# A change to a kernel

A Trainium2 kernel in Tile. Each change is traced through the code before it is run; then its result is given, and at the end why.

## The reference

~~~python
import numpy as np
import jax
import jax.numpy as jnp
def _softmax(x, axis=-1):
    return jax.nn.softmax(x, axis=axis)
def _gelu(x):
    return jax.nn.gelu(x, approximate=True)
def _silu(x):
    return jax.nn.silu(x)
def _sigmoid(x):
    return jax.nn.sigmoid(x)
def _layernorm(x, axis=-1, eps=1e-05):
    m = jnp.mean(x, axis=axis, keepdims=True)
    v = jnp.var(x, axis=axis, keepdims=True)
    return (x - m) / jnp.sqrt(v + eps)
def _scatter_add(tgt, idx, src, axis=0):
    return tgt.at[idx].add(src)
def _segment_sum(src, seg, n):
    return jax.ops.segment_sum(src, seg, n)
kernel_name = 'mk_gnn_ffn_d1_gnn_r8_36d904'
def setup_inputs(seed: int=0):
    np.random.seed(seed)
    _w = jnp.asarray
    def _rec_inputs():
        import jax
        import jax.numpy as jnp
        _gk = jax.random.key(seed)
        x = -0.0002117 + 1 * jax.random.normal(jax.random.fold_in(_gk, 1), (1250, 512), jnp.float32)
        src = jax.random.randint(jax.random.fold_in(_gk, 2), (40000,), 0, 1250, jnp.int32)
        dst = jax.random.randint(jax.random.fold_in(_gk, 3), (40000,), 0, 1250, jnp.int32)
        _o = jnp.argsort(dst, stable=True)
        src = src[_o]
        dst = dst[_o]
        return (x, src, dst)
    x, src, dst = _rec_inputs()
    def _L0_gnn_setup():
        import jax, jax.numpy as jnp
        import numpy as np
        N_NODES = 6250
        N_EDGES = 50000
        IN_DIM = 512
        OUT_DIM = 512
        key = jax.random.key(seed)
        k1, k2, k3, k4 = jax.random.split(key, 4)
        x = jax.random.normal(k1, (N_NODES, IN_DIM), dtype=jnp.float32)
        edge_index = jax.random.randint(k2, (2, N_EDGES), 0, N_NODES, dtype=jnp.int64)
        W = jax.random.normal(k3, (OUT_DIM, IN_DIM), dtype=jnp.float32) / np.sqrt(IN_DIM)
        b = jax.random.normal(k4, (OUT_DIM,), dtype=jnp.float32) * 0.01
        return {'x': x, 'edge_index': edge_index, 'W': W, 'b': b}
    _L0_gnn_all = _L0_gnn_setup()
    _L0_gnn_in = {k: v for k, v in _L0_gnn_all.items() if k in ('W', 'b')}
    del _L0_gnn_all
    def _L0_ffn_setup():
        import jax, jax.numpy as jnp
        import numpy as np
        B, T, D = (4, 1024, 512)
        E, F, CAP = (8, 256, 512)
        key = jax.random.key(seed)
        ks = jax.random.split(key, 6)
        s = 0.02
        return {'x': jax.random.normal(ks[0], (B, T, D), dtype=jnp.float32), 'Wr': jax.random.normal(ks[1], (D, E), dtype=jnp.float32) * s, 'W1': jax.random.normal(ks[2], (E, D, F), dtype=jnp.float32) * s, 'b1': jax.random.normal(ks[3], (E, F), dtype=jnp.float32) * s, 'W2': jax.random.normal(ks[4], (E, F, D), dtype=jnp.float32) * s, 'b2': jax.random.normal(ks[5], (E, D), dtype=jnp.float32) * s}
    _L0_ffn_all = _L0_ffn_setup()
    _L0_ffn_in = {k: v for k, v in _L0_ffn_all.items() if k in ('Wr', 'W1', 'b1', 'W2', 'b2')}
    del _L0_ffn_all
    return {'x': x, 'src': src, 'dst': dst, 'L0_gnn_W': _L0_gnn_in['W'], 'L0_gnn_b': _L0_gnn_in['b'], 'L0_ffn_Wr': _L0_ffn_in['Wr'], 'L0_ffn_W1': _L0_ffn_in['W1'], 'L0_ffn_b1': _L0_ffn_in['b1'], 'L0_ffn_W2': _L0_ffn_in['W2'], 'L0_ffn_b2': _L0_ffn_in['b2']}
def reference(x, src, dst, L0_gnn_W, L0_gnn_b, L0_ffn_Wr, L0_ffn_W1, L0_ffn_b1, L0_ffn_W2, L0_ffn_b2):
    import jax
    import jax.numpy as jnp
    def _L0_gnn_ref(x, edge_index, W, b):
        import jax, jax.numpy as jnp
        import numpy as np
        N_NODES = 6250
        N_EDGES = 50000
        IN_DIM = 512
        OUT_DIM = 512
        n = x.shape[0]
        loops = jnp.arange(n, dtype=edge_index.dtype)
        row = jnp.concatenate([edge_index[0], loops])
        col = jnp.concatenate([edge_index[1], loops])
        deg = jax.ops.segment_sum(jnp.ones(row.shape[0], dtype=x.dtype), row, num_segments=n)
        dis = jax.lax.rsqrt(deg)
        norm = dis[row] * dis[col]
        h = x @ W.T + b
        out = jax.ops.segment_sum(norm[:, None] * h[row], col, num_segments=n)
        return jax.nn.relu(out)
    def _L0_ffn_ref(x, Wr, W1, b1, W2, b2):
        import jax, jax.numpy as jnp
        import numpy as np
        B, T, D = (4, 1024, 512)
        E, F, CAP = (8, 256, 512)
        Bb, Tt, Dd = x.shape
        N = Bb * Tt
        C = min(CAP, N)
        x_flat = x.reshape(N, Dd)
        logits = x_flat @ Wr
        probs = jax.nn.softmax(logits, axis=0)
        vals, idx = jax.lax.top_k(probs.T, C)
        selected = x_flat[idx]
        h = jax.nn.gelu(jnp.einsum('ecd,edf->ecf', selected, W1) + b1[:, None, :], approximate=False)
        out_e = jnp.einsum('ecf,efd->ecd', h, W2) + b2[:, None, :]
        weighted = vals[..., None] * out_e
        output = jnp.zeros_like(x_flat).at[idx.reshape(-1)].add(weighted.reshape(-1, Dd))
        return output.reshape(Bb, Tt, Dd)
    edge_index = jnp.stack([src, dst])
    x = x + _L0_gnn_ref(_layernorm(x, axis=-1), edge_index, L0_gnn_W, L0_gnn_b)
    x = x + _L0_ffn_ref(_layernorm(x, axis=-1)[None], L0_ffn_Wr, L0_ffn_W1, L0_ffn_b1, L0_ffn_W2, L0_ffn_b2)[0]
    return x
_drawn_inputs = setup_inputs
def setup_inputs(seed=0):
    import zlib
    import numpy as np
    out = dict(_drawn_inputs(seed))
    spreads = {}
    factors = {'L0_gnn_b': 8.0,
     'L0_ffn_Wr': 8.0,
     'L0_ffn_W1': 8.0,
     'L0_ffn_b1': 52.506,
     'L0_ffn_W2': 8.0,
     'L0_ffn_b2': 64.0}
    for name, (base, spread) in spreads.items():
        noise = np.random.default_rng([zlib.crc32(name.encode()), seed]).standard_normal(out[name].shape)
        drawn = base * np.exp(spread * noise) if base else spread * noise
        out[name] = jnp.asarray(drawn.astype(out[name].dtype))
    for name, factor in factors.items():
        out[name] = (out[name] * factor).astype(out[name].dtype)
    return out
~~~

## The kernel

This version passes the check below. Parts that the changes do not touch are left out, as marked.

~~~python
from contextlib import ExitStack
import concourse.bass as bass
import concourse.tile as tile
from concourse import mybir
from concourse._compat import with_exitstack
F32 = mybir.dt.float32
F32R = mybir.dt.float32r
F16 = mybir.dt.float16
BF16 = mybir.dt.bfloat16
I32 = mybir.dt.int32
AF = mybir.ActivationFunctionType
ALU = mybir.AluOpType
AX = mybir.AxisListType
PSUM = bass.MemoryType.PSUM
DRAM = bass.MemoryType.DRAM
P = 128
EPS = 1e-5
CAP = 512
# ... lines 19 to 21 left out
BANK = 48
# ... lines 23 to 34 left out
def gnn_expert_choice_kernel(
    ctx: ExitStack,
    tc: tile.TileContext,
    x: bass.AP,
    dst: bass.AP,
    edges: bass.AP,
    gwT: bass.AP,
# ... lines 42 to 47 stand in the diff
    out: bass.AP,
):
    nc = tc.nc
    N, D = x.shape
    (NE,) = dst.shape
    E, F, _ = w2.shape
    NT = -(-N // P)
    NP = NT * P
    KD = D // P
    FJ = F // P
# ... lines 58 to 62 left out
    EC = NE // (ER * ECH)
    assert NSEG <= NG * P and NE == ER * ECH * EC and D == KD * P
    const = ctx.enter_context(tc.tile_pool(name="const", bufs=1))
    X = const.tile([P, NT, D], F32, name="X")
    xt = [X[:, t] for t in range(NT)]
# ... lines 68 to 70 left out
    ident = const.tile([P, P], F32, name="ident")
    id16 = const.tile([P, P], F16, name="id16")
    ones16 = const.tile([P, P], F16, name="ones16")
    eps = const.tile([P, 1], F32, name="eps")
    found = const.tile([P, NG], F32, name="found")
    dis = const.tile([P, NT], F32, name="dis")
    bad = const.tile([P, 1], I32, name="bad")
    deg = const.tile([P, NT], F32, name="deg")
# ... lines 79 to 91 stand in the diff
        nc.vector.bn_aggr(mv, stats)
        rstd = pool.tile([P, 1], F32, tag="rstd", name=f"rstd_{name}")
        nc.scalar.activation(rstd, mv[:, 1:2], AF.Sqrt, bias=eps)
        nc.vector.reciprocal(rstd, rstd)
        nc.vector.tensor_scalar(y, src_tile, mv[:, 0:1], rstd, op0=ALU.subtract, op1=ALU.mult)
# ... lines 97 to 100 left out
    p1 = tc.alloc_tile_pool(name="p1", bufs=1, side="right")
    work = tc.alloc_tile_pool(name="work", bufs=2, side="right")
    p2 = tc.alloc_tile_pool(name="p2", bufs=1, side="right")
    hot = tc.alloc_tile_pool(name="hot", bufs=3, side="right")
    psA = tc.alloc_tile_pool(name="psA", bufs=4, space=PSUM)
    psT = tc.alloc_tile_pool(name="psT", bufs=2, space=PSUM)
    psH = tc.alloc_tile_pool(name="psH", bufs=1, space=PSUM)
# ... lines 108 to 159 left out
    nc.vector.tensor_scalar(ident, diag, 0.0, None, op0=ALU.is_equal)
    nc.vector.tensor_scalar(id16, diag, 0.0, None, op0=ALU.is_equal)
# ... lines 162 to 166 left out
        pw = psH.tile([P, D], F32, tag="ph", name=f"pw{g}")
# ... lines 168 to 171 left out
        less = p2.tile([P, EC], F16, tag="less", name=f"less{g}")
# ... lines 173 to 203 left out
        nc.vector.scalar_tensor_tensor(k, hi, float(SEG), d, op0=ALU.mult, op1=ALU.add)
# ... lines 205 to 221 left out
    def check_found():
# ... lines 223 to 225 left out
        nc.tensor.matmul(pf, ones16, f16, start=True, stop=True)
        tot = work.tile([P, 1], F32, tag="tot", name="tot")
        nc.vector.tensor_reduce(tot, pf, AX.X, ALU.add)
        nc.vector.tensor_scalar(bad, tot, float(NE), None, op0=ALU.not_equal)
# ... lines 230 to 240 left out
    ADDED = ((6, 16),)
# ... lines 242 to 244 left out
    def degree(i, t):
        b0, b1 = ADDED[i]
        junk = work.tile([P, (b1 - b0) * BANK], BF16, tag="junk", name=f"junk{i}_{t}")
        nc.scalar.activation(
            junk, A[:, t, b0 * BANK : b1 * BANK].bitcast(F32), AF.Copy,
            accum_out=degp[:, i, t : t + 1],
# ... lines 251 to 267 left out
    def bank_mm(b):
        pa = psA.tile([P, NT, BANK], F32, tag="pa", name=f"cnt{b}")
# ... lines 270 to 293 left out
        return d0, n, pa
    def bank_out(d0, n, pa):
        nc.scalar.copy(A[:, :, d0 : d0 + n], pa[:, :, :n])
    gwh = p1.tile([P, KD, D], F32R, name="gwh")
# ... lines 298 to 318 stand in the diff
        nc.scalar.activation(y, xt[t], AF.Copy, accum_out=s[:, 0:1])
        nc.scalar.activation(s[:, 1:2], s[:, 0:1], AF.Copy, scale=-1.0 / D)
        nc.scalar.activation(y, xt[t], AF.Square, bias=s[:, 1:2], accum_out=s[:, 2:3])
        nc.scalar.activation(s[:, 2:3], s[:, 2:3], AF.Sqrt, bias=eps, scale=1.0 / D)
# ... lines 323 to 329 left out
        nc.scalar.activation(y, xt[t], AF.Identity, bias=s[:, 2:3], scale=s[:, 3:4])
        yt[t] = y
    def ln_bn(t):
        st = work.tile([P, 6], F32, tag="stats", name=f"st{t}")
# ... lines 334 to 344 left out
    def ln_dve(ts):
        st, mv, rs = {}, {}, {}
        for t in ts:
            st[t] = work.tile([P, 6], F32, tag="stats", name=f"st{t}")
# ... lines 349 to 378 left out
    def h_mm(t):
        ph = psH.tile([P, D], F32, tag="ph", name=f"ph{t}")
# ... lines 381 to 384 left out
        nc.tensor.matmul(ph, u, v, start=False, stop=True)
        phs[t] = ph
    def h_out(t):
        nc.scalar.copy(h[t], phs.pop(t))
    nc.sync.dma_start(gb2, gb[None, :].to_broadcast([BR, D]))
    load_x(nc.gpsimd, 2, 2)
    for k in range(KD):
# ... lines 392 to 404 stand in the diff
    nc.gpsimd.tensor_add(alone, alone, node)
    groups = [(s, s + SPG) for s in range(0, 12 * SPG, SPG)]
    s = 12 * SPG
    while s < NSEG:
        groups.append((s, min(NSEG, s + SPB)))
# ... lines 410 to 460 left out
    rt = tc.alloc_tile_pool(name="rt", bufs=1, side="right")
    wk = tc.alloc_tile_pool(name="wk", bufs=2, side="right")
    wp = tc.alloc_tile_pool(name="wp", bufs=1, side="right")
    zpool = tc.alloc_tile_pool(name="zp", bufs=1, side="right")
    rp = tc.alloc_tile_pool(name="rp", bufs=1, side="right")
    psP = ctx.enter_context(tc.tile_pool(name="psP", bufs=2, space=PSUM))
    psZ = ctx.enter_context(tc.tile_pool(name="psZ", bufs=2, space=PSUM))
    psU = ctx.enter_context(tc.tile_pool(name="psU", bufs=2, space=PSUM))
    psM = ctx.enter_context(tc.tile_pool(name="psM", bufs=2, space=PSUM))
    zh = zpool.tile([P, KD, NP], F32R, name="zh")
    zl = zpool.tile([P, KD, NP], F32R, name="zl")
    WN = KD * F
# ... lines 473 to 476 left out
    ws = {}
    def split_w(pool, e, raw, lo):
        wh = pool.tile([P, 2, WN], F32R, tag="wh", bufs=1, name=f"wh{e}")
        wl = pool.tile([P, 2, WN], F32R, tag="wl", bufs=1, name=f"wl{e}")
        for i in range(2):
            nc.scalar.copy(wh[:, i], raw[:, i])
            lo.tensor_sub(wl[:, i], raw[:, i], wh[:, i].bitcast(F32))
        ws[e] = tuple(
            (w[:, 0].rearrange("p (k f) -> p k f", k=KD), w[:, 1].rearrange("p (j d) -> p j d", j=FJ))
            for w in (wh, wl)
# ... lines 487 to 492 stand in the diff
    nc.sync.dma_start(b1_sb, b1T)
    R = P // E
    wrh = rt.tile([P, KD, E, R], F32R, name="wrh")
    wrl = rt.tile([P, KD, E, R], F32R, name="wrl")
# ... lines 497 to 501 left out
    jj = rt.tile([P, 4], I32, name="jj")
# ... lines 503 to 507 left out
    LEAST, MOST = 2.0**-31, 2.0 - 2.0**-23
    jt = rt.tile([P, len(SHIFTS)], I32, name="jt")
# ... lines 510 to 524 stand in the diff
    b4 = rt.tile([P, D], F32R, name="b4")
    nc.gpsimd.tensor_copy(b4, b4r)
    for b in (1, 3):
        q = slice(b * P // 4, (b + 1) * P // 4)
        nc.gpsimd.tensor_sub(b4[q], b4r[q], b4[q].bitcast(F32))
    v = rt.tile([P, NP], F32, name="v")
# ... lines 531 to 539 stand in the diff
        nc.vector.tensor_add(xt[i], xt[i], r)
        z = zlate[i] if i in zlate else wk.tile([P, D], F32, tag="z", bufs=2, name=f"z{i}")
        normalize(wk, z, xt[i], f"b{i}")
        n = min(P, N - i * P)
        nc.sync.dma_start(out[i * P : i * P + n, :], xt[i][:n])
        nc.sync.dma_start(zd[i * P : (i + 1) * P, :], z)
        return z
    def features(i, z):
        pz = psZ.tile([P, KD, P], F32, tag="pz", name=f"pz{i}")
# ... lines 549 to 553 left out
    def logits(g):
        n0, n = TOK[g]
        pl = psM.tile([P, 512], F32, tag="pm", name=f"pl{g}")
# ... lines 557 to 570 left out
    def slow():
        EW, UN = NE // ER, 8
        sl = tc.alloc_tile_pool(name="sl", bufs=1, side="right")
# ... lines 574 to 587 left out
        def clear(ps):
            nc.tensor.matmul(ps, none, ion[:, : ps.shape[1]], start=True, stop=False, skip_group_check=True)
        pd = psM.tile([P, 512], F32, tag="pm", name="pd")
        clear(pd[:, :NT])
        with tc.For_i(0, EW, UN) as i:
            c = sl.tile([ER, 2, UN], F32, tag="c", bufs=2, name="cd")
            nc.vector.tensor_copy(c, part[:, :2, bass.ds(i, UN)])
            for u in range(UN):
                sh = sl.tile([ER, P], F16, tag="sh", name="shd")
                nc.vector.tensor_scalar(sh, ion[:, :P], c[:, 0, u : u + 1], None, op0=ALU.is_equal)
                th = sl.tile([ER, NT], F16, tag="th", bufs=2, name="thd")
                nc.vector.tensor_scalar(th, ion[:, :NT], c[:, 1, u : u + 1], None, op0=ALU.is_equal)
                nc.tensor.matmul(pd[:, :NT], sh, th, start=False, stop=False, skip_group_check=True)
        ratio = sl.tile([P, NT], F32, name="ratio")
# ... lines 602 to 607 stand in the diff
            nc.vector.tensor_add(u, hh[t].bitcast(F32), hl[t].bitcast(F32))
            nc.vector.tensor_scalar(u, u, ratio[:, t : t + 1], None, op0=ALU.mult)
            nc.scalar.copy(hh[t], u)
            nc.vector.tensor_sub(hl[t], u, hh[t].bitcast(F32))
        for i in range(NT):
# ... lines 613 to 620 left out
            acc.append(psZ.tile([P, 512], F32, tag="pz", name=f"acc{i}_2"))
# ... lines 622 to 641 left out
            pa = psP.tile([P, D], F32, tag="pa", name=f"ps{i}") if i < NT - 1 else last
            for t0 in range(0, NT, 4):
                n = min(4, NT - t0)
                cnt = acc[t0 // 4].rearrange("p (t d) -> p t d", d=P)[:, :n]
# ... lines 646 to 649 left out
                for t in range(n):
                    for m, (a, u) in enumerate(((ah, hh), (ah, hl), (al, hh), (al, hl))):
                        nc.tensor.matmul(
                            pa, a[:, t], u[t0 + t], start=t0 + t + m == 0, stop=t0 + t == NT - 1 and m == 3
                        )
            if i < NT - 1:
                after(i, finish(i, pa))
# ... lines 657 to 662 stand in the diff
                nc.tensor.matmul(pas[i], a, hh[t], start=t == 0, stop=False)
                nc.tensor.matmul(pas[i], a, hl[t], start=False, stop=t == NT - 1)
        with tc.manual_schedule():
# ... lines 666 to 669 left out
            for i in range(2, NT):
                pas.append(psP.tile([P, D], F32, tag="pa", name=f"pa{i}") if i < NT - 1 else last)
# ... lines 672 to 682 left out
    last = psU.tile([P, D], F32, tag="pu", name="last")
    with tc.If(nc.values_load(bad[0:1, 0:1]) > 0) as c:
        slow()
    with c.Else():
        fast()
# ... lines 688 to 694 stand in the diff
    def fetch(e, i):
        raws[e, i] = r = me.tile([P, WN], F32, tag=f"raw{i}", bufs=1, name=f"raw{e}_{i}")
        load_w(nc.sync, r, e, i)
    for i in range(2):
# ... lines 699 to 711 stand in the diff
        f = slice(j * P, (j + 1) * P)
        for m, (w, z) in enumerate(((w1h, a), (w1l, a), (w1h, b))):
            for k in range(KD):
                nc.tensor.matmul(pu[:, :n], w[:, k, f], z[:, k], start=m + k == 0, stop=m == 2 and k == KD - 1)
                yield n
        return pu
    def down(e, a, b, po, js=range(FJ)):
        (_, w2h), (_, w2l) = ws[e]
        for j in js:
            for m, (u, w) in enumerate(((a, w2h), (a, w2l), (b, w2h))):
                nc.tensor.matmul(po, u[:, j], w[:, j], start=m + j == 0, stop=m == 2 and j == FJ - 1)
                yield D
    def activate(e, j, pu, n, h, l, lo, name):
        hf = wk.tile([P, 512], F32, tag="r", name=f"hf{name}")
# ... lines 726 to 749 stand in the diff
    nc.gpsimd.memset(prob[:, N:], 0.0)
    def fill(us):
        cols = us * 2400
        while cols > 0:
            n = next(filler, None)
            if n is None:
                return
            cols -= n
    def run(g, n=None):
        while n != 0:
            try:
                next(g)
            except StopIteration as end:
# ... lines 763 to 775 stand in the diff
        if e + 1 < E:
            fetch(e + 1, i)
        if i == 1:
            ws[e] = tuple(
                (w[:, 0].rearrange("p (k f) -> p k f", k=KD), w[:, 1].rearrange("p (j d) -> p j d", j=FJ))
                for w in (wh, wl)
            )
    n0, n = TOK[2]
    pl = psM.tile([P, 512], F32, tag="pm", name="pl2")
    zts, pzs = {}, {}
    i0, i1 = NT - 2, NT - 1
    def last_turn(i):
        pzs[i] = psZ.tile([P, KD, P], F32, tag="pz", name=f"pz{i}")
# ... lines 789 to 806 left out
    for i in (i0, i1):
        zts[i] = wk.tile([P, KD, P], F32, tag="z", bufs=2, name=f"zt{i}")
    last_turn(i0)
    nc.vector.tensor_copy(zts[i0], pzs[i0])
# ... lines 811 to 818 stand in the diff
    nc.vector.tensor_copy(zts[i1][:, KD // 2 :], pzs[i1][:, KD // 2 :])
    fill(0.3)
# ... lines 821 to 828 stand in the diff
    unit = re.tile([P, 1], I32, name="unit")
# ... lines 830 to 838 stand in the diff
        pt = psZ.tile([P, 4, P], F32, tag="pz", name=f"pt{t0}")
# ... lines 840 to 859 stand in the diff
            if s == WHOLE - 1:
                nc.vector.tensor_scalar(unit, c, 0x7F800000, None, op0=ALU.bitwise_and)
            if s == WHOLE:
                nc.vector.tensor_scalar(units, scales, unit.bitcast(F32), None, op0=ALU.mult)
            nc.vector.scalar_tensor_tensor(d, pj[:, 0:1], float(1 << sh), mark, op0=ALU.mult, op1=ALU.add)
        else:
            u = s - WHOLE - 1
            m = c.bitcast(F32)
# ... lines 868 to 874 stand in the diff
            )
        c = d
        if s == 0:
# ... lines 878 to 899 stand in the diff
    fill(0.4)
    def before(v, name):
        pr = psM.tile([P, 512], F32, tag="pm", name=name)
        pv = pr[:, : E * NT].rearrange("p (e t) -> p e t", e=E)
# ... lines 904 to 919 left out
    fill(0.8)
    left = re.tile([P, E], F32, name="left")
    nc.vector.tensor_scalar(left, pg[:, :E], -1.0, float(CAP), op0=ALU.mult, op1=ALU.add)
    sel = re.tile(TE, F16, name="sel")
# ... lines 924 to 933 stand in the diff
    pr_ = re.tile(TE, I32, name="pr_")
    nc.vector.tensor_scalar(pr_, posi, P - 1, None, op0=ALU.bitwise_and)
    pq = re.tile(TE, I32, name="pq")
    nc.vector.tensor_scalar(pq, posi, 7, None, op0=ALU.logical_shift_right)
    CQ = CAP // P
# ... lines 939 to 942 left out
    row2 = re.tile([P, E, NT, 2], BF16, name="row2")
    q4 = re.tile([P, E, NT, CQ], BF16, name="q4")
    VI, VW = 2, 3
    vals = re.tile([P, E, NT, VI + VW], BF16, name="vals")
# ... lines 947 to 954 stand in the diff
        n = [P, e1 - e0, NT, 2]
        nc.vector.scalar_tensor_tensor(
            row2[:, e0:e1], pr_[:, e0:e1, :, None].to_broadcast(n), 1.0,
            sel[:, e0:e1, :, None].to_broadcast(n), op0=ALU.add, op1=ALU.mult,
        )
        n = [P, e1 - e0, NT, CQ]
        nc.vector.tensor_tensor(
# ... lines 962 to 969 stand in the diff
        nc.vector.tensor_copy(vals[:, :, :, 2], wsel)
        nc.vector.tensor_sub(rest, wsel, vals[:, :, :, 2])
# ... lines 972 to 975 left out
    def place(e, v0, v1):
        n = v1 - v0
        if e not in rhs:
            rhs[e] = me.tile([P, NT, P], BF16, tag="rh", name=f"rh{e}")
            one_hot(rhs[e], iob, row2[:, e], P)
        rv = me.tile([P, NT, CQ, n], BF16, tag="rv", name=f"rv{e}_{v0}")
        nc.vector.tensor_mul(
            rv, q4[:, e, :, :, None].to_broadcast([P, NT, CQ, n]),
            vals[:, e, :, None, v0:v1].to_broadcast([P, NT, CQ, n]),
        )
        rvs[e] = rv, v0, v1
    def placed(e):
        rv, v0, v1 = rvs[e]
        n = v1 - v0
        pi = psM.tile([P, 512], F32, tag="pm", name=f"pi{e}_{v0}")
        for t in range(NT):
            nc.tensor.matmul(
                pi[:, : CQ * n], rhs[e][:, t], rv[:, t].rearrange("p q v -> p (q v)"), start=t == 0, stop=t == NT - 1
            )
        pv = me.tile([P, CQ, n], F32, tag="pv", name=f"pv{e}_{v0}")
        nc.vector.tensor_copy(pv, pi[:, : CQ * n].rearrange("p (q v) -> p q v", v=n))
        if v0 == 0:
            idx[e] = re.tile([P, CQ], I32, name=f"idx{e}")
            nc.vector.scalar_tensor_tensor(idx[e], pv[:, :, 0], float(P), pv[:, :, 1], op0=ALU.mult, op1=ALU.add)
        if v1 == VI + VW:
            a = VI - v0
            wgt[e] = re.tile([P, CQ], F32, name=f"wgt{e}")
            nc.vector.tensor_add(wgt[e], pv[:, :, a + 1], pv[:, :, a + 2])
            nc.vector.tensor_add(wgt[e], wgt[e], pv[:, :, a])
    zg = {}
    def gather(e, qs=range(CQ)):
        for q in qs:
            zg[e, q] = me.tile([P, D], F32, tag="zg", bufs=8, name=f"zg{e}_{q}")
            nc.gpsimd.indirect_dma_start(
# ... lines 1010 to 1030 stand in the diff
            n = min(4, NT - t0)
            pt = psZ.tile([P, 4, P], F32, tag="pz", name=f"pw{t0}")
            for t in range(n):
                nc.tensor.transpose(pt[:, t, :], w4[:, t0 + t].rearrange("p b c -> p (b c)"), ident)
# ... lines 1035 to 1052 stand in the diff
    gs = {}
    def turn(e, q):
        if q == 0:
            gs[e] = tuple(mg.tile([P, KD, CAP], F32R, tag=g, name=f"{g}{e}") for g in ("gh", "gl"))
        gh, gl = gs[e]
        pz = psZ.tile([P, KD, P], F32, tag="pz", name=f"pg{e}_{q}")
        for k in range(KD):
            nc.tensor.transpose(pz[:, k, :], zg[e, q][:, k * P : (k + 1) * P], ident)
# ... lines 1061 to 1096 stand in the diff
            high_w(2, 0)
            place(4, 0, VI + VW)
        else:
# ... lines 1100 to 1102 left out
            for j in range(FJ):
# ... lines 1104 to 1108 left out
                pu = run(g)
                activate(e, j, pu, CAP, eh[:, j], el[:, j], nc.vector, f"{e}_{j}")
                next_turn(2 * j + 1)
            if more:
                high_w(e + 1, 1)
# ... lines 1114 to 1142 stand in the diff
                    low_w(2, 0, nc.vector)
                    high_w(2, 1)
                if q == 1:
                    placed(4)
                if q == 3:
                    low_w(2, 1, nc.vector)
                    weights_t()
# ... lines 1150 to 1162 stand in the diff
    from concourse.bass_utils import run_bass_kernel_spmd
    x, b1 = np.asarray(x), np.asarray(L0_ffn_b1)
    given = {
        "x": x,
        "dst": dst,
        "edges": np.pad(np.stack([src, dst], axis=1), ((0, SEGCAP), (0, 0)), constant_values=-1),
        "gwT": np.asarray(L0_gnn_W).T,
# ... lines 1170 to 1175 stand in the diff
    }
    nc = bacc.Bacc("TRN2", target_bir_lowering=False, num_devices=1)
    arrays, args = {}, []
    for name in _INS:
        a = np.ascontiguousarray(given[name])
        arrays[f"in_{name}"] = a
        args.append(
            nc.dram_tensor(f"in_{name}", a.shape, mybir.dt.from_np(a.dtype), kind="ExternalInput").ap()
        )
    args.append(nc.dram_tensor("out_0", x.shape, F32, kind="ExternalOutput").ap())
# ... lines 1186 to 1189 left out
~~~

## The check

Each version is built for the chip and then run in the instruction-level simulator with its race detector on. The run must end, and the outputs must be finite and agree with the reference within bounds. A version can fail by a data race, a semaphore race, a deadlock, NaN or inf, wrong values, a read of memory that it has not written, or a refusal by the build. The simulator fills memory that was never written with NaN and refuses most reads of bytes that still belong to an earlier tile. Tile gives a tile its slot at its first write; tiles of one tag take their slots in the order in which the code first writes them, while other ready work may be reordered; a deadlock over slots is found when the kernel is built.

## Change 1, to the kernel above

~~~diff
--- before.py
+++ after.py
@@ -42,6 +42,7 @@
     gb: bass.AP,
     wr: bass.AP,
     w1: bass.AP,
+    b1: bass.AP,
     b1T: bass.AP,
     w2: bass.AP,
     b2: bass.AP,
@@ -79,13 +80,14 @@
     b1_sb = const.tile([P, E * FJ], F32, name="b1_sb")
     dram = ctx.enter_context(tc.tile_pool(name="dram", bufs=1, space=DRAM))
     zd = dram.tile([NP, D], F32, name="zd")
+    hd = dram.tile([NP, F], F32, name="hd")
     TAIL = N - (NT - 1) * P
     def load_x(q, t, n=1):
         if t + n == NT:
             q.dma_start(xt[t][:TAIL], x[t * P :, :])
         else:
             q.dma_start(X[:, t : t + n], x[t * P : (t + n) * P, :].rearrange("(u p) d -> p u d", p=P))
-    def normalize(pool, y, src_tile, name):
+    def normalize(pool, y, src_tile, name, eps=eps):
         stats = pool.tile([P, 6], F32, tag="stats", name=f"stats_{name}")
         nc.vector.bn_stats(stats, src_tile)
         mv = pool.tile([P, 2], F32, tag="mv", name=f"mv_{name}")
@@ -298,21 +300,19 @@
     gwl = p1.tile([P, KD, D], F32R, name="gwl")
     BR = 33
     gb2 = p1.tile([BR, D], F32, name="gb2")
-    gbh = p1.tile([BR, D], F32R, name="gbh")
     gbs = p1.tile([BR, D], F32R, name="gbs")
     one2 = p1.tile([BR, P], F32R, name="one2")
     one1 = p1.tile([1, P], F32, name="one1")
     nc.vector.memset(one1, 1.0)
+    def bias_rows(parts, ones, b):
+        nc.gpsimd.tensor_copy(parts, b)
+        nc.gpsimd.tensor_sub(parts[BR - 1 :], b[BR - 1 :], parts[BR - 1 :].bitcast(F32))
+        nc.gpsimd.tensor_scalar(ones, ones16[:BR], 0.0, None, op0=ALU.mult)
+        for r in (0, BR - 1):
+            nc.gpsimd.tensor_copy(ones[r : r + 1], ones16[r : r + 1])
     yt, sp, pp, lns, phs = {}, {}, {}, {}, {}
     def w_low(k):
         nc.gpsimd.tensor_sub(gwl[:, k], gw[:, k], gwh[:, k].bitcast(F32))
-    def b_high():
-        nc.scalar.copy(one2, ones16[:BR])
-        nc.scalar.copy(gbh, gb2)
-    def b_split():
-        nc.gpsimd.tensor_scalar(gbs, gb2, 0.0, None, op0=ALU.mult)
-        nc.gpsimd.tensor_copy(gbs[:1], gb2[:1])
-        nc.gpsimd.tensor_sub(gbs[BR - 1 :], gb2[BR - 1 :], gbh[BR - 1 :].bitcast(F32))
     def ln_stats(t):
         s = work.tile([P, 4], F32, tag="lns", bufs=4, name=f"lns{t}")
         y = work.tile([P, D], F32, tag="y", bufs=4, name=f"y{t}")
@@ -392,13 +392,12 @@
         nc.scalar.copy(gwh[:, k], gw[:, k])
         if k == 1:
             ln_dve((0, 1))
-    b_high()
     for t in range(4, NT - 1, 2):
         load_x(nc.gpsimd, t, min(2, NT - 1 - t))
     load_x(nc.gpsimd, NT - 1)
     for k in range(KD):
         w_low(k)
-    b_split()
+    bias_rows(gbs, one2, gb2)
     nc.gpsimd.iota(node, pattern=[[P, NT]], base=0, channel_multiplier=1, allow_small_or_imprecise_dtypes=True)
     nc.gpsimd.tensor_scalar(alone, node, float(ADDED[0][0] * BANK), None, op0=ALU.is_lt)
     nc.gpsimd.tensor_scalar(node, node, float(ADDED[-1][1] * BANK), None, op0=ALU.is_ge)
@@ -487,6 +486,14 @@
         )
     wr_sb = rt.tile([P, KD, E], F32, name="wr_sb")
     nc.sync.dma_start(wr_sb, wr.rearrange("(k p) e -> p k e", p=P))
+    nc.gpsimd.tensor_scalar(wr_sb, wr_sb, 1.0 / 64, None, op0=ALU.mult)
+    xs = wk.tile([P, D], F32, bufs=1, name="xs")
+    xeps = rt.tile([P, 1], F32, name="xeps")
+    b0r = xs[:BR, :F]
+    nc.sync.dma_start(b0r, b1[0:1, :].to_broadcast([BR, F]))
+    b0s = rt.tile([BR, F], F32R, name="b0s")
+    one0 = rt.tile([BR, P], F32R, name="one0")
+    bias_rows(b0s, one0, b0r)
     raw0 = rp.tile([P, 2, WN], F32, name="raw0")
     for i in range(2):
         load_w(nc.sync, raw0[:, i], 0, i)
@@ -510,15 +517,23 @@
     for s, sh in enumerate(SHIFTS):
         nc.vector.tensor_scalar(jt[:, s : s + 1], jj[:, 1:2], sh, None, op0=ALU.logical_shift_left)
     nc.vector.tensor_scalar(jt[:, 0:1], jt[:, 0:1], BASE, None, op0=ALU.bitwise_or)
-    jf = rt.tile([P, 3], F32, name="jf")
+    jf = rt.tile([P, 5], F32, name="jf")
     nc.vector.tensor_scalar(jf[:, 0:1], jj[:, 1:2], 0.0, None, op0=ALU.is_gt)
     nc.vector.tensor_copy(jf[:, 1:2], jj[:, 2:3])
     nc.vector.tensor_copy(jf[:, 2:3], jj[:, 1:2])
+    nc.vector.tensor_scalar(jf[:, 3:4], jj[:, 1:2], 1.0, None, op0=ALU.add)
+    nc.vector.tensor_scalar(jf[:, 4:5], jj[:, 1:2], 0.0, None, op0=ALU.is_equal)
     iei = rp.tile([P, P], F32, name="iei")
     nc.gpsimd.iota(iei, pattern=[[1, E], [0, R]], base=0, channel_multiplier=0, allow_small_or_imprecise_dtypes=True)
     same = rt.tile([P, P], F16, name="same")
     nc.vector.tensor_scalar(same, iei, jf[:, 1:2], jf[:, 0:1], op0=ALU.is_equal, op1=ALU.mult)
-    b4r = rp.tile([P, D], F32, name="b4r")
+    same1 = rt.tile([P, P], F16, name="same1")
+    nc.vector.tensor_scalar(same1, iei, jf[:, 1:2], None, op0=ALU.is_equal)
+    firsts = rt.tile([P, E], F32, name="firsts")
+    nc.vector.tensor_scalar(firsts, iei[:, ::R], jf[:, 1:2], jf[:, 4:5], op0=ALU.is_equal, op1=ALU.mult)
+    LATE = 2
+    zlate = {NT - LATE: wk.tile([P, D], F32, bufs=1, name="zlate")}
+    b4r = zlate[NT - LATE]
     nc.gpsimd.memset(b4r, 0.0)
     for b in range(4):
         nc.sync.dma_start(b4r[b * P // 4 : b * P // 4 + E], b2)
@@ -531,9 +546,11 @@
     nc.gpsimd.memset(v[:, N:], 4.0)
     TOK = [(0, 512), (512, 512), (1024, N - 1024)]
     mx = rt.tile([P, 5], F32, name="mx")
-    LATE = 2
-    zlate = {NT - LATE: wk.tile([P, D], F32, bufs=1, name="zlate")}
     rp.release()
+    def scale_last(root, eng):
+        r = root[:, NT - 1 : NT]
+        eng.tensor_scalar(xs, xt[NT - 1], r, None, op0=ALU.mult)
+        eng.tensor_scalar(xeps, r, r, EPS, op0=ALU.mult, op1=ALU.mult)
     def finish(i, pa):
         r = wk.tile([P, D], F32, tag="r", name=f"r{i}")
         nc.scalar.activation(r, pa, AF.Relu, scale=dis[:, i : i + 1])
@@ -602,6 +619,7 @@
         nc.vector.tensor_scalar(ratio, pd[:, :NT], 1.0, None, op0=ALU.add)
         nc.scalar.activation(ratio, ratio, AF.Sqrt)
         nc.vector.reciprocal(dis, ratio)
+        scale_last(ratio, nc.vector)
         nc.vector.tensor_mul(ratio, dis, deg)
         for t in range(NT):
             u = wk.tile([P, D], F32, tag="r", name=f"v{t}")
@@ -657,6 +675,7 @@
         sl.release()
     def fast():
         pas = [psP.tile([P, D], F32, tag="pa", name=f"pa{i}") for i in range(2)]
+        scale_last(deg, nc.gpsimd)
         def add_up(i, ts):
             for t in ts:
                 a = A[:, t, i * P : (i + 1) * P]
@@ -688,7 +707,6 @@
     for q in (hh_pool, hpool, adj):
         q.release()
     re = tc.alloc_tile_pool(name="re", bufs=1)
-    dn = tc.alloc_tile_pool(name="dn", bufs=1)
     me = tc.alloc_tile_pool(name="me", bufs=2)
     ctx.enter_context(tc.manual_schedule(engines={nc.tensor.engine, nc.vector.engine, nc.scalar.engine}))
     raws = {}
@@ -699,13 +717,12 @@
         fetch(1, i)
     minus = re.tile([P, P], F16, name="minus")
     nc.gpsimd.tensor_scalar(minus, id16, jf[:, 2:3], -1.0, op0=ALU.mult, op1=ALU.mult)
+    minus1 = re.tile([P, P], F16, name="minus1")
+    nc.gpsimd.tensor_scalar(minus1, id16, jf[:, 3:4], -1.0, op0=ALU.mult, op1=ALU.mult)
     scales = re.tile([P, 3], F32, name="scales")
     for s, sh in enumerate(SHIFTS[-3:]):
         nc.gpsimd.memset(scales[:, s : s + 1], 2.0 ** (sh - 23))
-    hd = tc.alloc_tile_pool(name="hd", bufs=1)
-    hdh = hd.tile([P, FJ, NP], F32R, name="hdh")
-    hdl = hd.tile([P, FJ, NP], F32R, name="hdl")
-    y0 = dn.tile([P, NT, D], F32, name="y0")
+    mo = tc.alloc_tile_pool(name="mo", bufs=2)
     def up(e, j, n, a, b, name):
         (w1h, _), (w1l, _) = ws[e]
         pu = psU.tile([P, 512], F32, tag="pu", name=name)
@@ -726,24 +743,27 @@
         nc.scalar.activation(hf[:, :n], pu[:, :n], AF.Gelu, bias=b1_sb[:, e * FJ + j : e * FJ + j + 1])
         nc.scalar.copy(h, hf[:, :n])
         lo.tensor_sub(l, hf[:, :n], h.bitcast(F32))
-    def dense_up(c):
-        n0, n = ((0, 512), (512, 512), (1024, 256))[c]
-        for j in range(FJ):
-            s = slice(n0, n0 + n)
-            pu = yield from up(0, j, n, zh[:, :, s], zl[:, :, s], f"u0_{c}_{j}")
-            activate(0, j, pu, n, hdh[:, j, s], hdl[:, j, s], nc.gpsimd, f"0_{c}_{j}")
-    def dense_down(t):
-        c = slice(t * P, (t + 1) * P)
-        po = (psU if t % 2 else psP).tile([P, D], F32, tag="pu" if t % 2 else "pa", name=f"o0_{t}")
-        yield from down(0, hdh[:, :, c], hdl[:, :, c], po)
-        nc.scalar.copy(y0[:, t], po)
+    gelus = []
+    def turn_out():
+        if gelus:
+            t, pu = gelus.pop(0)
+            hf = mo.tile([P, F], F32, tag="hf", bufs=3, name=f"hf0_{t}")
+            nc.scalar.activation(hf, pu[:, :F], AF.Gelu)
+            nc.sync.dma_start(hd[t * P : (t + 1) * P, :], hf)
     def dense():
-        yield from dense_up(0)
-        yield from dense_up(1)
-        yield from dense_up(2)
-        nc.scalar.activation(prob[:, :N], v[:, :N], AF.Exp, scale=-64.0, accum_out=tot[:, 0:1])
+        (w1h, _), (w1l, _) = ws[0]
         for t in range(NT):
-            yield from dense_down(t)
+            if len(gelus) > 1:
+                turn_out()
+            c = slice(t * P, (t + 1) * P)
+            pu = psU.tile([P, 512], F32, tag="pu", name=f"u0_{t}")
+            for m, (z, w) in enumerate(((zh, w1h), (zh, w1l), (zl, w1h))):
+                for k in range(KD):
+                    nc.tensor.matmul(pu[:, :F], z[:, k, c], w[:, k], start=m + k == 0, stop=False)
+                    yield F
+            nc.tensor.matmul(pu[:, :F], one0, b0s, start=False, stop=True)
+            gelus.append((t, pu))
+            yield F
     filler = dense()
     prob = re.tile([P, NP], F32, tag="prob", name="prob")
     tot = re.tile([P, 2], F32, name="tot")
@@ -763,13 +783,14 @@
                 return end.value
             n = n and n - 1
     w_parts = {}
-    def high_w(e, i):
+    def high_w(e, i, half=None):
         pool = me if e % 2 else wp
-        if i == 0:
+        if i == 0 and not half:
             w_parts[e] = tuple(
                 pool.tile([P, 2, WN], F32R, tag=g, bufs=1, name=f"{g}{e}") for g in ("wh", "wl")
             )
-        nc.scalar.copy(w_parts[e][0][:, i], raws[e, i])
+        c = slice(None) if half is None else slice(half * WN // 2, (half + 1) * WN // 2)
+        nc.scalar.copy(w_parts[e][0][:, i, c], raws[e, i][:, c])
     def low_w(e, i, eng):
         wh, wl = w_parts[e]
         eng.tensor_sub(wl[:, i], raws[e, i], wh[:, i].bitcast(F32))
@@ -811,8 +832,14 @@
     fill(0.9)
     last_logits(i0)
     zlate[i1] = re.tile([P, D], F32, name="zlast")
-    finish(i1, last)
+    ylast = re.tile([P, D], F32, name="ylast")
+    nc.vector.scalar_tensor_tensor(ylast, last, 0.0, xs, op0=ALU.max, op1=ALU.add)
+    normalize(wk, zlate[i1], ylast, f"b{i1}", xeps)
+    nc.gpsimd.tensor_scalar(xt[i1], ylast, dis[:, i1 : i1 + 1], None, op0=ALU.mult)
+    nc.sync.dma_start(out[i1 * P :, :], xt[i1][:TAIL])
+    nc.sync.dma_start(zd[i1 * P :, :], zlate[i1])
     last_max(i0)
+    turn_out()
     fill(1.4)
     last_turn(i1)
     nc.scalar.copy(zts[i1][:, : KD // 2], pzs[i1][:, : KD // 2])
@@ -821,8 +848,10 @@
     last_logits(i1)
     last_max(i1)
     nc.vector.tensor_reduce(mx[:, 4:5], mx[:, :4], AX.X, ALU.max)
-    nc.vector.tensor_scalar(v[:, n0:N], pl[:, :n], mx[:, 4:5], -1.0 / 64, op0=ALU.subtract, op1=ALU.mult)
-    nc.vector.tensor_scalar(v[:, :n0], v[:, :n0], mx[:, 4:5], -1.0 / 64, op0=ALU.subtract, op1=ALU.mult)
+    SIGNS = 600
+    nc.scalar.activation(v[:, :SIGNS], v[:, :SIGNS], AF.Identity, bias=mx[:, 4:5], scale=-1.0)
+    nc.vector.tensor_scalar(v[:, n0:N], pl[:, :n], mx[:, 4:5], -1.0, op0=ALU.subtract, op1=ALU.mult)
+    nc.vector.tensor_scalar(v[:, SIGNS:n0], v[:, SIGNS:n0], mx[:, 4:5], -1.0, op0=ALU.subtract, op1=ALU.mult)
     fill(1.5)
     cand = [re.tile([P, 1], I32, name=f"cand{i}") for i in range(2)]
     mark = re.tile([P, 1], I32, name="mark")
@@ -830,9 +859,11 @@
     units = re.tile([P, 3], F32, name="units")
     cnt = re.tile([P, 1], F32, name="cnt")
     ok16 = re.tile([P, 1], F16, name="ok16")
-    less = re.tile([P, N], BF16, tag="less", name="less")
+    less = re.tile([P, N - SIGNS], BF16, name="less")
+    sign = re.tile([P, SIGNS], BF16, name="sign")
+    sum_ = re.tile([P, 1], F32, name="sum_")
+    most = re.tile([P, 1], F32, name="most")
     TE = [P, E, NT]
-    probT = re.tile(TE, F32, name="probT")
     vT = re.tile(TE, F32, name="vT")
     def to_tokens(a, aT, t0):
         n = min(4, NT - t0)
@@ -840,20 +871,21 @@
         for t in range(n):
             nc.tensor.transpose(pt[:, t, :], a[:, (t0 + t) * P : (t0 + t + 1) * P], ident)
         nc.scalar.copy(aT[:, :, t0 : t0 + n], pt.rearrange("p t (e r) -> p e t r", r=R)[:, :, :n, 0])
-    def to_end():
-        for t0 in range(0, NT, 4):
-            to_tokens(prob, probT, t0)
     c = jt[:, 0:1]
     S = len(SHIFTS)
     WHOLE = S - 4
     for s, sh in enumerate(SHIFTS):
+        nc.scalar.activation(sign, v[:, :SIGNS], AF.Sign, bias=c.bitcast(F32), scale=-1.0, accum_out=sum_)
         nc.vector.tensor_scalar(
-            less, v[:, :N], c.bitcast(F32), None, op0=ALU.is_lt, op1=ALU.add, accum_out=cnt
-        )
+            less, v[:, SIGNS:N], c.bitcast(F32), None, op0=ALU.is_lt, op1=ALU.add, accum_out=cnt
+        )
+        turn_out()
         pj = psM.tile([P, 512], F32, tag="pm", name=f"pj{s}")
-        nc.tensor.matmul(pj[:, 0:1], minus, ones16[:, 0:1], start=True, stop=False)
-        nc.vector.tensor_scalar(ok16, cnt, float(CAP), None, op0=ALU.is_lt)
-        nc.tensor.matmul(pj[:, 0:1], same, ok16, start=False, stop=True)
+        end = s + 1 == S
+        nc.tensor.matmul(pj[:, 0:1], (minus, minus1)[end], ones16[:, 0:1], start=True, stop=False)
+        nc.vector.tensor_scalar(most, cnt, -2.0, float(2 * CAP - SIGNS), op0=ALU.mult, op1=ALU.add)
+        nc.vector.tensor_tensor(ok16, sum_, most, op=ALU.is_lt)
+        nc.tensor.matmul(pj[:, 0:1], (same, same1)[end], ok16, start=False, stop=True)
         d = cand[s % 2]
         if s <= WHOLE:
             nc.vector.tensor_tensor(mark, c, jt[:, s + 1 : s + 2], op=ALU.bitwise_or)
@@ -868,7 +900,7 @@
             if s + 1 < S:
                 m = mark.bitcast(F32)
                 nc.vector.scalar_tensor_tensor(
-                    m, units[:, u + 1 : u + 2], jf[:, 2:3], c.bitcast(F32), op0=ALU.mult, op1=ALU.add
+                    m, units[:, u + 1 : u + 2], jf[:, 3:4] if s + 2 == S else jf[:, 2:3], c.bitcast(F32), op0=ALU.mult, op1=ALU.add
                 )
             nc.vector.scalar_tensor_tensor(
                 d.bitcast(F32), pj[:, 0:1], units[:, u : u + 1], m, op0=ALU.mult, op1=ALU.add
@@ -878,22 +910,19 @@
             for t0 in range(0, NT, 4):
                 to_tokens(v, vT, t0)
             nc.gpsimd.tensor_scalar(vT, vT, LEAST, MOST, op0=ALU.max, op1=ALU.min)
-            fill(0.9)
+            fill(0.6)
             last_split(i0)
         elif s == 1:
             last_split(i1)
-            high_w(1, 0)
-            fill(1.75)
-        elif s == 2:
-            high_w(1, 1)
-            fill(1.75)
-        elif s == S - 2:
-            low_w(1, 0, nc.gpsimd)
-            fill(1.75)
-        elif s == S - 1:
-            pass
-        else:
-            fill(1.75)
+            fill(1.0)
+        elif s < 4:
+            high_w(1, 0, s - 2)
+            fill(1.0)
+        elif s < S - 1:
+            high_w(1, 1, s - 4)
+            if s == 4:
+                low_w(1, 0, nc.gpsimd)
+            fill(1.0)
     bar = c.bitcast(F32)
     pb = psZ.tile([P, 4, P], F32, tag="pz", name="pb")
     nc.tensor.transpose(pb[:, 0, :], bar.to_broadcast([P, P]), ident)
@@ -924,10 +953,7 @@
     nc.vector.tensor_tensor(sel, pe, left[:, :, None].to_broadcast(TE), op=ALU.is_lt)
     nc.vector.tensor_mul(sel, sel, eq)
     nc.vector.tensor_add(sel, sel, gt)
-    nc.vector.reciprocal(tot[:, 1:2], tot[:, 0:1])
     pos = before(sel, "pos")
-    nc.scalar.activation(prob[:, :N], prob[:, :N], AF.Copy, scale=tot[:, 1:2])
-    nc.scalar.activation(tot[:, 0:1], tot[:, 0:1], AF.Gelu)
     fill(1.5)
     posi = re.tile(TE, I32, name="posi")
     nc.vector.tensor_copy(posi, pos)
@@ -947,8 +973,9 @@
     nc.gpsimd.iota(vals[:, :, :, 0], pattern=[[0, E], [1, NT]], base=0, channel_multiplier=0, allow_small_or_imprecise_dtypes=True)
     nc.gpsimd.iota(vals[:, :, :, 1], pattern=[[0, E], [0, NT]], base=0, channel_multiplier=1, allow_small_or_imprecise_dtypes=True)
     wsel = re.tile(TE, F32, name="wsel")
+    share = re.tile([P, E], F32, name="share")
     rest = re.tile(TE, F32, name="rest")
-    w4 = re.tile([P, NT, 4, P // 4], F32, tag="less", name="w4")
+    w4 = re.tile([P, NT, 4, P // 4], F32, name="w4")
     nc.gpsimd.memset(w4, 0.0)
     idx, wgt, rhs = {}, {}, {}
     def rows(e0, e1):
@@ -962,8 +989,16 @@
             q4[:, e0:e1], pq[:, e0:e1, :, None].to_broadcast(n), io4[:, None, None, :].to_broadcast(n),
             op=ALU.is_equal,
         )
+    def probs():
+        nc.scalar.activation(prob[:, :N], v[:, :N], AF.Exp, scale=-64.0, accum_out=tot[:, 0:1])
+        nc.scalar.activation(tot[:, 1:2], tot[:, 0:1], AF.Gelu)
     def weights():
-        nc.vector.tensor_mul(wsel, probT, sel)
+        nc.vector.reciprocal(tot[:, 1:2], tot[:, 0:1])
+        nc.vector.tensor_scalar(share, firsts, tot[:, 1:2], None, op0=ALU.mult)
+        pt = psZ.tile([P, NT, E], F32, tag="pz", name="pt")
+        for t in range(NT):
+            nc.tensor.matmul(pt[:, t], prob[:, t * P : (t + 1) * P], share, start=True, stop=True)
+        nc.vector.tensor_tensor(wsel, pt.rearrange("p t e -> p e t"), sel, op=ALU.mult)
         nc.scalar.copy(
             w4[:, :, :, :E], wsel.rearrange("p e t -> p t e")[:, :, None, :].to_broadcast([P, NT, 4, E])
         )
@@ -1010,21 +1045,30 @@
                 out=zg[e, q], out_offset=None, in_=zd,
                 in_offset=bass.IndirectOffsetOnAxis(ap=idx[e][:, q : q + 1], axis=0),
             )
-    rows(1, 2)
+    hq = {}
+    def gather_hidden():
+        for q in range(CQ):
+            hq[q] = me.tile([P, F], F32, tag="hq", bufs=CQ, name=f"hq{q}")
+            nc.gpsimd.indirect_dma_start(
+                out=hq[q], out_offset=None, in_=hd,
+                in_offset=bass.IndirectOffsetOnAxis(ap=idx[0][:, q : q + 1], axis=0),
+            )
+    rows(0, 2)
+    place(0, 0, VI)
+    fill(100.0)
+    while gelus:
+        turn_out()
+    placed(0)
+    gather_hidden()
+    probs()
     place(1, 0, VI)
     placed(1)
     gather(1)
-    to_end()
-    fill(1.0)
     rows(2, E)
     weights()
-    place(1, VI, VI + VW)
-    place(2, 0, VI + VW)
-    fill(1.0)
-    placed(1)
-    fill(0.6)
-    placed(2)
-    gather(2)
+    place(0, VI, VI + VW)
+    placed(0)
+    low_w(1, 1, nc.vector)
     wT = re.tile([P, NP], F32R, tag="prob", name="wT")
     def weights_t():
         for t0 in range(0, NT, 4):
@@ -1035,18 +1079,19 @@
             o = wT[:, t0 * P : (t0 + n) * P].rearrange("e (t c) -> e t c", c=P)
             nc.scalar.copy(o, pt[:, :n, :])
             nc.vector.tensor_sub(o[P // 2 :], pt[P // 2 :, :n, :], o[P // 2 :].bitcast(F32))
+    cm = {}
     def common(t):
         pb = psZ.tile([P, D], F32, tag="pz", name=f"pb{t}")
         nc.tensor.matmul(pb, wT[:, t * P : (t + 1) * P], b4, start=True, stop=True)
-        nc.vector.scalar_tensor_tensor(
-            y0[:, t], y0[:, t], wsel[:, 0, t : t + 1], pb, op0=ALU.mult, op1=ALU.add
-        )
-    def add_common(t, n=1):
+        if t % 2 == 0:
+            cm[0] = mg.tile([P, 2, D], F32, tag="cm", name=f"cm{t}")
+        nc.vector.tensor_copy(cm[0][:, t % 2], pb)
+    def add_common(t, n):
         if t + n == NT:
-            nc.gpsimd.dma_start(out[t * P :, :], y0[:TAIL, t], accum_op=ALU.add)
+            nc.gpsimd.dma_start(out[t * P :, :], cm[0][:TAIL, t % 2], accum_op=ALU.add)
         else:
             nc.gpsimd.dma_start(
-                out[t * P : (t + n) * P, :].rearrange("(t p) d -> p t d", p=P), y0[:, t : t + n], accum_op=ALU.add
+                out[t * P : (t + n) * P, :].rearrange("(t p) d -> p t d", p=P), cm[0][:, :n], accum_op=ALU.add
             )
     zpool.release()
     mg = tc.alloc_tile_pool(name="mg", bufs=2, side="right")
@@ -1061,36 +1106,68 @@
         c = slice(q * P, (q + 1) * P)
         nc.scalar.copy(gh[:, :, c], pz)
         nc.vector.tensor_sub(gl[:, :, c], pz, gh[:, :, c].bitcast(F32))
+    hs = {}
+    def turn_hidden(q):
+        if q == 0:
+            hs[0] = tuple(mo.tile([P, FJ, CAP], F32R, tag=g, bufs=1, name=f"{g}0") for g in ("eh", "el"))
+        eh, el = hs[0]
+        pz = psZ.tile([P, FJ, P], F32, tag="pz", name=f"ph{q}")
+        for j in range(FJ):
+            nc.tensor.transpose(pz[:, j, :], hq[q][:, j * P : (j + 1) * P], ident)
+        c = slice(q * P, (q + 1) * P)
+        nc.scalar.copy(eh[:, :, c], pz)
+        nc.vector.tensor_sub(el[:, :, c], pz, eh[:, :, c].bitcast(F32))
+    cs = [slice(q * P, (q + 1) * P) for q in range(CQ)]
+    added = []
+    def add_out(e, q, po):
+        y = mo.tile([P, D], F32, tag="y", bufs=4, name=f"y{e}_{q}")
+        nc.scalar.activation(y, po, AF.Copy, scale=wgt[e][:, q : q + 1])
+        st = nc.gpsimd.indirect_dma_start(
+            out=out, out_offset=bass.IndirectOffsetOnAxis(ap=idx[e][:, q : q + 1], axis=0),
+            in_=y, in_offset=None, compute_op=ALU.add,
+        )
+        if q == 0:
+            added.clear()
+        for o in added:
+            tc.declare_no_dep(st.ins, o.ins, reason="an expert's tokens differ")
+        added.append(st)
+    turn_hidden(0)
+    turn_hidden(1)
+    for q in range(CQ):
+        po = psP.tile([P, D], F32, tag="pa", name=f"o0_{q}")
+        run(down(0, *(h[:, :, cs[q]] for h in hs[0]), po))
+        add_out(0, q, po)
+        if q == 0:
+            place(1, VI, VI + VW)
+        if q < 2:
+            turn_hidden(q + 2)
+        if q == 1:
+            placed(1)
+            place(2, 0, VI + VW)
+        if q > 0:
+            turn(1, q - 1)
+    placed(2)
+    gather(2)
     for e in range(1, E):
-        if e > 1:
-            gh, gl = gs.pop(e)
+        gh, gl = gs.pop(e)
         more = e + 1 < E
         def next_turn(q):
             if more:
                 turn(e + 1, q)
                 if e + 2 < E:
                     gather(e + 2, (q,))
-        if e > 1:
-            eh, el = (mo.tile([P, FJ, CAP], F32R, tag=g, bufs=1, name=f"{g}{e}") for g in ("eh", "el"))
+        eh, el = (mo.tile([P, FJ, CAP], F32R, tag=g, bufs=1, name=f"{g}{e}") for g in ("eh", "el"))
         if e == 1:
+            gs[1] = gh, gl
             H = CAP // 2
-            turn(1, 0)
             place(3, 0, VI + VW)
-            fill(1.0)
-            turn(1, 1)
-            low_w(1, 1, nc.vector)
-            fill(100.0)
-            hd.release()
-            mo = tc.alloc_tile_pool(name="mo", bufs=2)
-            eh, el = (mo.tile([P, FJ, CAP], F32R, tag=g, bufs=1, name=f"{g}{e}") for g in ("eh", "el"))
-            gh, gl = gs[1]
             for b in range(2):
                 s = slice(b * H, (b + 1) * H)
                 for j in range(FJ):
                     pu = run(up(1, j, H, gh[:, :, s], gl[:, :, s], f"u1_{b}_{j}"))
                     activate(1, j, pu, H, eh[:, j, s], el[:, j, s], nc.vector, f"1_{b}_{j}")
-                    if b == 0:
-                        turn(1, 2 + j)
+                    if b == 0 and j == 0:
+                        turn(1, 3)
                 if b == 0:
                     placed(3)
                     gather(3)
@@ -1114,29 +1191,19 @@
             if e + 3 < E:
                 placed(e + 3)
         po = []
-        cs = [slice(q * P, (q + 1) * P) for q in range(CQ)]
         for q in range(3):
             if q == 2:
                 po.append(psM.tile([P, 512], F32, tag="pm", name=f"o{e}_{q}"))
             else:
                 po.append(psP.tile([P, D], F32, tag="pa", name=f"o{e}_{q}"))
             run(down(e, eh[:, :, cs[q]], el[:, :, cs[q]], po[q], (0,)))
-        now = []
         for q in range(CQ):
             if q < 3:
                 run(down(e, eh[:, :, cs[q]], el[:, :, cs[q]], po[q], (1,)))
             else:
                 po.append(psP.tile([P, D], F32, tag="pa", name=f"o{e}_{q}"))
                 run(down(e, eh[:, :, cs[q]], el[:, :, cs[q]], po[q]))
-            y = mo.tile([P, D], F32, tag="y", bufs=4, name=f"y{e}_{q}")
-            nc.scalar.activation(y, po[q], AF.Copy, scale=wgt[e][:, q : q + 1])
-            st = nc.gpsimd.indirect_dma_start(
-                out=out, out_offset=bass.IndirectOffsetOnAxis(ap=idx[e][:, q : q + 1], axis=0),
-                in_=y, in_offset=None, compute_op=ALU.add,
-            )
-            for o in now:
-                tc.declare_no_dep(st.ins, o.ins, reason="an expert's tokens differ")
-            now.append(st)
+            add_out(e, q, po[q])
             if e == 1:
                 turn(2, q)
                 if q == 0:
@@ -1150,13 +1217,17 @@
             t = 4 * (e - 2) + q
             if 0 <= t < NT:
                 common(t)
+                if t == NT - 2:
+                    add_common(t, 1)
+                elif t == NT - 1:
+                    add_common(t, 1)
+                elif t % 2:
+                    add_common(t - 1, 2)
         if e > 1 and more:
             low_w(e + 1, 1, nc.vector)
-        for t, n in {2: ((0, 4),), 3: ((4, 4),), 4: ((8, 1), (9, 1))}.get(e, ()):
-            add_common(t, n)
-    for q in (mg, wp, wk, rt, mo, me, dn, re):
+    for q in (mg, wp, wk, rt, mo, me, re):
         q.release()
-_INS = ["x", "dst", "edges", "gwT", "gb", "wr", "w1", "b1T", "w2", "b2"]
+_INS = ["x", "dst", "edges", "gwT", "gb", "wr", "w1", "b1", "b1T", "w2", "b2"]
 def kernel(x, src, dst, L0_gnn_W, L0_gnn_b, L0_ffn_Wr, L0_ffn_W1, L0_ffn_b1, L0_ffn_W2, L0_ffn_b2):
     import numpy as np
     import concourse.bacc as bacc
@@ -1170,6 +1241,7 @@
         "gb": L0_gnn_b,
         "wr": L0_ffn_Wr,
         "w1": L0_ffn_W1,
+        "b1": b1,
         "b1T": b1.reshape(-1, 128).T,
         "w2": L0_ffn_W2,
         "b2": L0_ffn_b2,
~~~

### Trace

1. Hunks in order.
- Input `b1`; DRAM tile `hd` [1280, 256]; `normalize` takes `eps`.
- `bias_rows` replaces `b_high`/`b_split`; `gbh` is gone.
- `wr_sb` scaled by 1/64; new `xs`, `xeps`, `b0s`, `one0`; `jf` has 5 columns; `same1`, `firsts`; `b4r` lives in the `zlate` tile.
- `scale_last`, in both branches.
- `dn`, `hdh`, `hdl`, `y0` removed; `mo` allocated early; `minus1`.
- `dense` is token-major: tag `pu`, Gelu, store to `hd`.
- `high_w` in halves; the last tile goes through `ylast`.
- `v` split at `SIGNS` = 600; Sign counts on ScalarE; last step uses `minus1`/`same1`.
- `probs`, `weights` through a matmul; `gather_hidden`, `turn_hidden`, `add_out`, `cm`, interleaved `add_common`.

2. Bias rows. `parts` receives the rounded `b` on 33 rows, then row 32 becomes b minus its rounding. `ones` is 0 except rows 0 and 32. The product is therefore high plus low. `gbs` and `one2` are written on GpSimd before any use printed below. The operands of `h_mm` are in left-out lines; the removed code also put the two parts in `gbs`. For `b0s`, the source `b0r = xs[:BR, :F]` is DMA-written on all 33 rows, and `scale_last` overwrites `xs` later under the same tile, so the dependency is seen.

3. The last tile. Is `deg` a degree or its root? In `slow`, `dis = 1/ratio`, then `tensor_mul(ratio, dis, deg)` forms a correction factor, so `deg` holds the root. Then relu(pa) + x·root is the wanted row times root, its variance grows by root², and `xeps` = root²·EPS matches. Multiplying by `dis` restores x. `slow` calls `scale_last(ratio, ...)` before overwriting `ratio`. `scalar_tensor_tensor(ylast, last, 0.0, xs, ...)` has one PSUM tensor, which is legal.

4. Slots of `pu` (2). `last` takes one, `u0_0` the other, and `u0_1` needs the slot of `last`. Could PE block on `u0_1` ahead of work that VectorE needs to reach `ylast`? One token tile yields 12 + 1 = 13 times 256 columns. The printed `fill(0.9)` is 2160 columns, 9 yields, so `u0_1` has not started when the `ylast` read is emitted. Lines 789 to 806 are unseen. After that, `turn_out()`, in `if len(gelus) > 1` or called between the fills, emits the reader of `u0_{t-2}` before `u0_t` is written, e.g. t = 5 follows the read of 3; t = 9 follows 7. No cycle appears.

5. Does `dense` read `zh`/`zl` of tiles 8 and 9 before `last_split` writes them? Tile 8 begins after 104 yields. Printed fills up to `last_split(i0)` are 0.9, 1.4, 0.3, 1.5 and 0.6: 9+14+3+15+6 = 47 at most. `last_split(i1)` follows directly at s = 1. The reads come later.

6. The halves of `high_w`. The branches give `high_w(1, 0, 0)`, `(1, 0, 1)` at s = 2, 3 and `high_w(1, 1, s - 4)` for 4 ≤ s < S-1. With S = 8 there would be a half numbered 2. `SHIFTS` is not printed, but `LEAST` = 2^-31 and `MOST` just under 2 span 5 exponent bits and 23 mantissa bits, 28 bits, and R = 16 rows settle 4 each: S = 7 is implied. Then s = 4, 5 give halves 0 and 1. `i == 0 and not half` creates tiles at half 0 only. `low_w(1, 0, nc.gpsimd)` at s = 4 follows both halves.

7. Counting. Sign sums to less − greater over 600; `less` counts 650. `sum_ < 1024 − 600 − 2·cnt` means 2·less + equal < 1024. At the wanted value less = 511, equal = 1 gives 1023, true. Just above it, less = 512 fails. Only an exact fp32 tie at the threshold departs, and with 1250 continuous logits that is remote. `sum_` and `most` are both fresh each step. The ScalarE part reads `c`, whose two buffers alternate under tracked dependencies.

8. The last step. Candidates become base + (r+1)·unit, since `jf[:, 3:4]` is used when s + 2 == S. `minus1` subtracts r+1 and `same1` counts all 16 rows, so d = base + count·unit. The same largest passing value results.

9. Scale of v. `wr_sb`/64 makes `pl` and `mx` carry 1/64, so −1.0 replaces −1/64, and `Exp` keeps −64. Columns [0,600), [600,1024) and [1024,1250) cover N.

10. Weights. `share` is `firsts`/total, so each matmul picks row r = 0 of each expert and transposes. Ten start=True groups share one bank in disjoint columns: `first_mm` clears bits, not data, as the Trainium skill's PSUM page states, and each group is a single matmul. `prob[:, N:]` is set to zero. `wT` takes the `prob` slot only after those reads.

11. Expert 0. `rows(0, 2)`, `place(0, 0, VI)`, then `fill(100.0)` (240000 columns) ends the generator and `while gelus` drains it, all before `gather_hidden` reads `hd`. All 1280 rows are stored. `rh0` is last read by the second `placed(0)`, ahead of `rh2`; `rh1` by `placed(1)`, ahead of `rh3`. `hq` has 4 slots. `eh`/`el` have one slot; `down(0)` finishes in PE order before expert 1 writes. `turn_hidden(2)` and `(3)` precede their `down`. `high_w(2, 0)`, which reuses the weight slot of expert 0, comes later still.

12. Output adds. Order for e = 2: scatters 0, 1, add of tiles 0–1, scatters 2, 3, add of tiles 2–3. `declare_no_dep` covers only scatters of one expert, whose rows differ. Could scatter 3 lose its order with the first add? It is likely issued on the GpSimd queue behind scatter 2, which waits for that add's completion before issue, though `manual_schedule` does not list GpSimd here; the DMA page of the Trainium skill names such a semaphore wait as the ordering. `cm` is written in both halves before a two-tile add; tile 8 adds half 0 alone, tile 9 `[:TAIL, 1]`.

13. Space. On the right, `zpool` frees 2·20480 = 40960 bytes; `gh`/`gl` with two buffers take 32768 and `cm` 2·4096 = 8192, exactly 40960. On the left, `y0` (20480) and the hidden pair (20480) go, while `mo` (about 19 KiB) now stands beside `me` and `re`, which grow by roughly 4 KiB for `hq` and under 10 KiB for the rest. The early phase grows by about 4 KiB in `rt` and `wk`; that total cannot be formed.

14. Weighing. No printed line yields a certain fault. The riskiest new access is the gather from `hd`, closed by `fill(100.0)` and `while gelus: turn_out()` ahead of it. Residual doubts are the early-phase space and the left-out lines. A pass is forecast.

Verdict before the run: it passes the check (chance of passing: 79 in 100).

### Result

The version passed the check.

## Why change 1 passed

A near version produced NaN or inf:

~~~text
NonfiniteError: hd_74 has 26112 nan elements, 79.6875% of the runs that the gather moves
~~~

From that version to this one:

~~~diff
--- before.py
+++ after.py
@@ -1057,8 +1057,8 @@
     place(0, 0, VI)
     fill(100.0)
+    while gelus:
+        turn_out()
     placed(0)
     gather_hidden()
-    while gelus:
-        turn_out()
     probs()
     place(1, 0, VI)
~~~

The easiest place to break was the gather of expert 0's Gelu rows from the DRAM tile `hd`. `dense()` queues each result, and a trip stores an earlier one only where `if len(gelus) > 1: turn_out()` finds two queued. When `fill(100.0)` ends the generator, token tiles 8 and 9 are still in `gelus`, with no store to `hd` emitted. `while gelus:` / `turn_out()` then emits both stores before `gather_hidden()`.

The rule comes from the code and the message. Tile orders a read behind writes that stand earlier in the code; a write that stands later can only be made to wait for the read.

The near version puts the same loop after `gather_hidden()`, so rows 1024 to 1279 of `hd` are unwritten when read. The message's 26112 NaN elements are 102 rows of 256, or 79.6875% of a 128-row gather. If list positions follow token order (`before` is left out), this is likely the last gather, `hq3`, whose tokens lie mostly in the last two tiles. What a chip would return from those rows is not run.

The trace in hindsight. The forecast was right. Step 11 decided it: "all before `gather_hidden` reads `hd`", and step 14 named the same access and the same closing lines, which the near version confirms by moving them. Recounted: 13 yields per tile, 104 before tile 8, 47 printed yields, the 1024 comparison, 40960 bytes on the right.

Steps 2 (`h_mm`), 4 (the lines before `last_turn(i0)`), 6 (S = 7 inferred, `SHIFTS` unseen) and 13 (early-phase total) rested on left-out lines. The pass settles the space and slot doubts for this build, and shows that the left-out lines do no harm in the simulator; it settles no ordering on a chip.

To carry over. When a generator's results are stored through a deferred queue, count the entries still queued when the generator ends. Check that the code drains them before the first indirect read of that DRAM tile.
